# A change to a kernel

A Trainium2 kernel in raw Bass. Each change is traced through the code before it is run; then its result is given, and at the end why.

## The inputs

From the reference program:

~~~python
kernel_name = 'mk_gnn_preln_d2_gnn_r32_00f11a'
~~~

The reference program's inputs, by name, type and shape:

~~~text
x: float32 [3125, 256]
src: int32 [53125]
dst: int32 [53125]
edge_attr_64: float32 [53125, 64]
edge_weight: float32 [53125]
L0_gnn_w1: float32 [64, 256]
L0_gnn_b1: float32 [256]
L0_gnn_w2: float32 [256, 256]
L0_gnn_b2: float32 [256]
L0_gnn_ln_w: float32 [256]
L0_gnn_ln_b: float32 [256]
L0_gnn_wq: float32 [256, 256]
L0_gnn_bq: float32 [256]
L0_gnn_wk: float32 [256, 256]
L0_gnn_bk: float32 [256]
L0_gnn_wv: float32 [256, 256]
L0_gnn_bv: float32 [256]
L0_gnn_wo: float32 [256, 256]
L0_gnn_bo: float32 [256]
L0_gnn_gate: float32 [1]
L1_gnn_W: float32 [256, 256]
L1_gnn_a_l: float32 [1, 4, 64]
L1_gnn_a_r: float32 [1, 4, 64]
~~~

## The kernel

This version passes the check below. Parts that the changes do not touch are left out, as marked.

~~~python
from contextlib import ExitStack
import numpy as np
import concourse.bass as bass
from concourse import mybir
ALU = mybir.AluOpType
ACT = mybir.ActivationFunctionType
AX = mybir.AxisListType
DVE = mybir.EngineType.DVE
PE = mybir.EngineType.PE
ACT_ENGINE = mybir.EngineType.Activation
F32 = mybir.dt.float32
BF16 = mybir.dt.bfloat16
I32 = mybir.dt.int32
P = 128
# ... lines 15 to 21 left out
FRONT = 32
class Step:
    def __init__(self, k, u, unroll, total):
        self.k, self.u, self.unroll, self.total = k, u, unroll, total
    def back(self, d):
        return Step(self.k, self.u - d, self.unroll, self.total)
    @property
    def n(self):
        return self.k * self.unroll + self.u
    def real(self):
        return not isinstance(self.k, int) or 0 <= self.n < self.total
    def end(self):
        return isinstance(self.k, int) and self.n == self.total - 1
    def first(self, count):
        return isinstance(self.k, int) and self.n < count
    def slot(self, ring):
        return self.u % ring
    def turn(self, ring):
        return self.k * (self.unroll // ring) + self.u // ring
def run(eng, total, unroll, lag, body):
    head = min(-(-(lag + max(unroll, 4)) // unroll), total // unroll)
    tail = total // unroll
    def turn(k, steps):
        for u in range(steps):
            body(Step(k, u, unroll, total))
    for k in range(head):
        turn(k, unroll)
    if tail > head:
        with eng.Fori(head, tail) as k:
            turn(k, unroll)
    for k in range(tail, -(-(total + lag) // unroll)):
        turn(k, min(unroll, total + lag - k * unroll))
def gnn_kernel(nc, x, src, dst, edge_attr_64, edge_weight, w1, b1, w2, b2, ln_w, ln_b, wq, bq, wk, bk,
               wv, bv, wo, bo, gate, W, a_l, a_r, out):
    N, H = x.shape
    E, RBF = edge_attr_64.shape
    NH0 = 8
    HD0 = H // NH0
    _, NH1, HD1 = a_l.shape
    HE = HD1 + 1
    NT = -(-N // P)
# ... lines 63 to 65 left out
    CC = NBLK * COLS
# ... lines 67 to 69 left out
    GJ = 2
    GE = GJ * P
    NG = (E + NT * (GE - 1)) // GE
    NG = -(-NG // 4) * 4
    NS = NG * GE
    MINUSED = -(-E // GE)
    REC = H + 4
    KVX = 3 * H
    HR = NH1 * HE
    HP = HR + NH1
    ROW1 = HP + 3 * NH1 // 2
    SKIP = 65536.0
    BG = 4
    NB = NG // BG
    ME = BG + 1
    PARTS = 3 * NH1
# ... lines 86 to 93 left out
    RT = NG * GJ // 4
# ... lines 95 to 99 left out
    rows_dram = nc.dram_tensor("sorted_rows", [NG * GJ, P], BF16, kind="Internal").ap()
    with ExitStack() as ctx:
        def sb(name, shape, dt=F32):
            return ctx.enter_context(nc.sbuf_tensor(name, shape, dt))
        def sem(name):
            return ctx.enter_context(nc.semaphore(name))
        iota1 = sb("iota1", [P, P])
        iota_g = sb("iota_g", [P, NG])
        row_no = sb("row_no", [P, 1])
        ident = sb("ident", [P, P])
        ident_b = sb("ident_b", [P, P], BF16)
        minus_b = sb("minus_b", [P, P], BF16)
# ... lines 112 to 127 stand in the diff
        gate_bc = sb("gate_bc", [P, 1])
        xs = sb("xs", [P, NT, H])
        hq = sb("hq", [P, NT, H])
        mv = sb("mv", [P, NT, 2])
        rstd = sb("rstd", [P, NT])
        nmr = sb("nmr", [P, NT])
# ... lines 134 to 139 left out
        acc0 = work[:, 0:NT * H].rearrange("p (t n) -> p t n", t=NT)
# ... lines 141 to 150 left out
        gt_f = sb("gt_f", [P, NG])
        gt_i = sb("gt_i", [P, FRONT + NG + 24], I32)
# ... lines 153 to 156 left out
        meta_s = sb("meta_s", [P, NG, GJ, 2])
        arena_n = 13056
        arena = sb("arena", [P, arena_n])
# ... lines 160 to 184 left out
        before = carve(CC + 4)
# ... lines 186 to 193 left out
        recB = carve(8 * GJ * REC).rearrange("p (s c n) -> p s c n", s=8, c=GJ)
# ... lines 195 to 197 left out
        prod = carve(GJ * H).rearrange("p (c n) -> p c n", c=GJ)
        msgP = carve(2 * GJ * H).rearrange("p (s c n) -> p s c n", s=2, c=GJ)
        msgA = carve(2 * GJ * H).rearrange("p (s c n) -> p s c n", s=2, c=GJ)
# ... lines 201 to 226 left out
        assert 5 * BE <= NT * H
        idxB = sb("idxB", [P, 8, GJ], I32)
        srcB = sb("srcB", [P, 8, GJ])
        behind = NT * (H + NH1 * HE)
        oneh = work[:, behind:behind + 8 * GJ * P].rearrange("p (s c n) -> p s c n", s=8, c=GJ)
        behind += 8 * GJ * P
# ... lines 233 to 244 stand in the diff
        zz = sb("zz", [P, BG + 1, NH1])
        hmx = sb("hmx", [P, 2, ME, 2, 3, NH1])
        hmx_high = hmx.rearrange("p s e m q h -> p (s e m q h)").bitcast(BF16).rearrange(
            "p (s e n t) -> p s e n t", s=2, e=ME, t=2)[:, :, :, :, 1]
        hl_high = hl.rearrange("p t q h -> p (t q h)").bitcast(BF16).rearrange(
            "p (t q h u) -> p t q h u", t=NT, q=3, u=2)[:, :, :, :, 1]
# ... lines 251 to 262 left out
        ps = ctx.enter_context(nc.psum_tensor("ps", [P, 8, 512], F32))
        tr = (ps[:, 0, 0:2 * P], ps[:, 7, 0:2 * P])
        trh = ps[0:PARTS, 0, :]
        agg1 = (ps[:, 5, 0:NH1 * HE], ps[:, 7, 0:NH1 * HE])
        S = {}
        def s(name):
            if name not in S:
                S[name] = sem(name)
            return S[name]
# ... lines 272 to 280 stand in the diff
            _, values = nc.values_load_multi_w_load_instructions(
                gt_i[0:1, bass.ds(k * 16 + (FRONT - lag + 8 * half), 8)], engines=(eng,), min_val=0, max_val=NT - 1,
                skip_runtime_bounds_check_because="the table's values are bounded by the minimum with NT - 1")
            return values
        def rows_in(r):
            return s(f"kvx_in{r}") if r < 8 else s(f"scattered{r - 8}")
        def rows_bc_in(r):
            return s(f"rec_in{r}")
        ROWS_BC = 16 * (NG // 8)
        def rows_base(r):
            return 32 * (NG // 8) if r < 8 else 16 * 4 * (QUADS // 8)
        def tile_at(q, d):
            i = q - NODE_AT - d
            return i // 3 if i >= 0 and i % 3 == 0 and i // 3 < NT else None
        def slot_tile(q, point):
            b = 4 * (q - SLOT_AT) + point - 2
# ... lines 297 to 302 stand in the diff
            return rows[:, st.slot(4), :].rearrange("p (h d) -> p h d", d=HE)[:, :, 0:HD1]
        def msg1(st):
            r = st.slot(8)
            return msg1_low[:, r, :, :] if r < 4 else msg1_high[:, r - 4, :, :]
        def kvx_g(st):
            r = st.slot(8)
            return kvx_low[:, r, :, :] if r < 4 else kvx_high[:, r - 4, :, :]
# ... lines 310 to 312 left out
        def _(sp):
# ... lines 314 to 325 left out
            for half in range(2):
                sp.dma_start(w1_sb[half * RBF:(half + 1) * RBF, :], w1[:, :]).then_inc(s("mw_in"), 16)
# ... lines 328 to 332 left out
            sp.dma_start(b2_bc[:, :], row_bc(b2, H)).then_inc(s("mw_in"), 16)
# ... lines 334 to 339 left out
            sp.dma_start(rec_dram[MINUSED * GE:NS, :].rearrange("(g p j) n -> p g (j n)", p=P, j=GJ),
                         zrows[:, :].unsqueeze(1).to_broadcast([P, NG - MINUSED, GJ * REC])).then_inc(s("zeroed"), 16)
# ... lines 342 to 344 left out
            def zero_pads(t):
                g = sp.value_load(zg_i[0:1, bass.ds(t, 1)], min_val=0, max_val=NG + NT - 1)
                sp.dma_start(rec_dram[bass.ds(g * GE, GE), :].rearrange("(p j) n -> p (j n)", j=GJ),
# ... lines 348 to 355 left out
            for t, v in ((lnw_bc, ln_w), (lnb_bc, ln_b), (bo_bc, bo)):
# ... lines 357 to 361 left out
            sp.dma_start(gate_bc[:, :], row_bc(gate, 1)).then_inc(s("w_in"), 16)
# ... lines 363 to 382 left out
                    load_rbf(q // 4 + 1)
                if tile_at(q, 4) is not None:
                    store_kvx(tile_at(q, 4))
            for r in range(8):
                sp.wait_ge(s(f"scattered{r}"), 16 * 4 * (QUADS // 8))
            def load_rec(st):
                if not st.first(8):
                    sp.wait_ge(s("msgP_ready"), st.n - 7)
                sp.dma_start(recB[:, st.slot(8), :, :].rearrange("p c n -> p (c n)"),
                             rec_dram[bass.ds(st.n * GE, GE), :].rearrange("(p j) n -> p (j n)", j=GJ)).then_inc(
                                 s(f"rec_in{st.slot(8)}"), 16)
            run(sp, NG, 8, 0, load_rec)
            def store_row1(st):
                i = st.n
                sp.wait_ge(s("row1_ready"), i + 1)
                rows = NLAST if isinstance(i, int) and i == NT - 1 else P
                sp.dma_start(row1_dram[bass.ds(i * P, rows), 0:HR], row1[0:rows, st.slot(4), :]).then_inc(
# ... lines 400 to 402 left out
            run(sp, NT, 4, 0, lambda st: store_row1(st) if st.real() else None)
# ... lines 404 to 408 left out
            def load_rows(st):
                if not st.real():
                    return
                if not st.first(4):
                    sp.wait_ge(s("pen"), st.n - 3)
                sp.dma_start(rows_bc[:, st.slot(4), :],
                             rows_dram[bass.ds(st.n * (BG * GJ), BG * GJ), :].rearrange(
                                 "c e -> (c e)").partition_broadcast(P)).then_inc(rows_bc_in(st.slot(4)), 16)
            run(sp, NB, 4, 0, load_rows)
# ... lines 418 to 425 left out
        def _(pool):
# ... lines 427 to 434 left out
            pool.iota(iota_g[:, :], [[1, NG]], base=0, channel_multiplier=0,
                      allow_small_or_imprecise_dtypes=True).then_inc(s("iota"), 1)
            pool.memset(ones[:, :], 1.0).then_inc(s("const"), 1)
            pool.memset(gt_i[:, :], 0).then_inc(s("gt_fill"), 1)
# ... lines 439 to 446 left out
            for q in range(QUADS):
                pool.wait_ge(s("rows_cut"), q + 1)
                alone(pool)
                for c in range(4):
                    pool.indirect_dma_start(
                        rec_dram[:, :], bass.IndirectOffsetOnAxis(ap=pos_i[:, 4 * q + c:4 * q + c + 1], axis=0),
# ... lines 453 to 458 left out
            def last_row(st, ring):
                return row_n if st.first(ring) else row_last
            def gather0(st):
                pool.wait_ge(s("idxB_ready"), st.n + 1)
                if not st.first(8):
# ... lines 464 to 466 left out
                for j in range(GJ):
                    pool.indirect_dma_start(
                        kvx_g(st)[:, j, :], None, kvx_dram[:, :],
                        bass.IndirectOffsetOnAxis(ap=idxB[:, st.slot(8), j:j + 1], axis=0),
                        bounds_check=last_row(st, 8), oob_is_err=False).then_inc(
                            s(f"kvx_in{st.slot(8)}"), 16)
            run(pool, NG, 8, 0, gather0)
            pool.wait_ge(s("msgA_ready"), NG)
            pool.wait_ge(s("msgP_ready"), NG)
            pool.memset(acc1[:, :, :], 0.0).then_inc(s("acc1_zero"), 1)
            pool.memset(gmx[:, :, :, 0:1], -BIG).then_inc(s("acc1_zero"), 1)
            pool.wait_ge(s("acc0_done"), NG)
# ... lines 479 to 483 left out
            def products(st):
                i, r = st.n, st.slot(2)
                if not st.first(2):
# ... lines 487 to 491 left out
            run(pool, NT, 4, 0, lambda st: products(st) if st.real() else None)
# ... lines 493 to 496 left out
            def gather1(st):
# ... lines 498 to 501 left out
                if not st.first(16):
                    pool.wait_ge(s("msg1_ready"), st.n - 15)
                alone(pool)
                for j in range(GJ):
                    pool.indirect_dma_start(
                        row1_g[:, st.slot(16), j, :], None, row1_dram[:, :],
                        bass.IndirectOffsetOnAxis(ap=idxC[:, batch(st).slot(4), st.u % BG, j:j + 1], axis=0),
                        bounds_check=last_row(st, 16), oob_is_err=False).then_inc(
                            rows_in(st.slot(16)), 16)
            run(pool, NG, 16, 0, gather1)
        @block.scalar
        def _(act):
# ... lines 514 to 516 left out
            def relu_h(i):
                act.activation(hq[:, i, :], xs[:, i, :], ACT.Relu, bias=nmr[:, i:i + 1],
                               scale=rstd[:, i:i + 1]).then_inc(s("h_ready"), 1)
            def norm(i):
                if i >= 4:
                    act.wait_ge(s(f"kvx_out{i % 4}"), 16 * (i // 4))
                act.activation(kvx_st[:, i % 4, 2 * H:3 * H], hq[:, i, :], ACT.Identity, bias=nmr[:, i:i + 1],
# ... lines 524 to 530 left out
            for q in range(QUADS + 2):
# ... lines 532 to 534 left out
                if 0 <= n < QUADS:
# ... lines 536 to 539 left out
                    for m in range(2):
                        act.activation(hidT[:, n % 2, m, :, :], ps[:, bank:bank + 2, m * 256:m * 256 + 256],
                                       ACT.Silu, bias=b1_sb[:, m:m + 1]).then_inc(s("hidT"), 1)
                c = q - 2
                if c >= 0:
                    act.wait_ge(s("metaA_ready"), c + 1)
                    for t in range(2):
                        act.wait_ge(s("recA_ready"), 2 * c + t + 1)
                        for i in (2 * t, 2 * t + 1):
                            row = recA[:, c % 8, i, :]
                            ins = act.activation(row[:, 0:H], row[:, 0:H], ACT.Copy, scale=row[:, H:H + 1])
                    ins.then_inc(s("rows_cut"), 1)
# ... lines 552 to 565 left out
            def one_hot_away(st, src_ready, away_ready):
                act.wait_ge(src_ready, st.n + 1)
                for j in range(GJ):
                    act.activation(away[:, st.slot(2), j, :], iota1[:, :], ACT.Abs, bias=srcB[:, st.slot(8), j:j + 1],
                                   scale=-1.0).then_inc(away_ready, 1)
            def one_hot_near(st, away_ready, made, used):
                act.wait_ge(away_ready, 2 * st.n + 2)
                if not st.first(8):
                    act.wait_ge(used, st.n - 7)
                act.activation(oneh[:, st.slot(8), :, :], away[:, st.slot(2), :, :], ACT.Relu, bias=1.0,
                               scale=-1.0).then_inc(made, 1)
            def layer0(f):
                if f.real():
                    r8 = f.slot(8)
                    act.wait_ge(s(f"rec_in{r8}"), 16 * f.turn(8) + 16)
                    if not f.first(8):
                        act.wait_ge(s(f"kvx_in{r8}"), 32 * f.turn(8))
                    act.copy(idxB[:, r8, :], recB[:, r8, :, H + 2]).then_inc(s("idxB_ready"), 1)
                    act.copy(srcB[:, r8, :], recB[:, r8, :, H + 1]).then_inc(s("srcB_ready"), 1)
# ... lines 585 to 599 stand in the diff
                    one_hot_near(st, s("away0"), s("oneh0"), s("agg0_ready"))
                c = st.back(1)
                if c.real():
                    act.wait_ge(s("oneh_tr0"), c.n + 1)
                    if not c.first(2):
                        act.wait_ge(s("qe_ready"), c.n - 1)
                    r = c.slot(2)
                    act.copy(onehT[:, r, :, :], tr[r].rearrange("p (c e) -> p c e", c=GJ)).then_inc(s("onehT0"), 1)
                a = st.back(3)
# ... lines 609 to 615 stand in the diff
            run(act, NG, 8, 7 + AHEAD, layer0)
            def copy_aT(st):
                act.wait_ge(s("a_tr"), st.n + 1)
                if not st.first(2):
                    act.wait_ge(s("wo_mm"), st.n - 1)
                act.copy(aT[:, st.slot(2), :, :], tr[st.slot(2)].rearrange(
                    "p (c e) -> p c e", c=2)).then_inc(s("aT"), 1)
            run(act, NT, 2, 0, lambda st: copy_aT(st) if st.real() else None)
# ... lines 624 to 628 left out
            def node1(st):
                if st.real():
                    i, r = st.n, st.slot(2)
                    if not st.first(2):
                        act.wait_ge(s("h2_tr"), i - 1)
                    act.activation(h2[:, r, :], xs[:, bass.ds(i, 1), :].rearrange("p a n -> p (a n)"), ACT.Relu,
                                   bias=nmr[:, bass.ds(i, 1)], scale=rstd[:, bass.ds(i, 1)]).then_inc(s("h2"), 1)
                b = st.back(1)
                if b.real():
                    act.wait_ge(s("h2_tr"), b.n + 1)
                    if not b.first(2):
# ... lines 640 to 642 left out
                c = st.back(2)
                if c.real():
                    act.wait_ge(s("w_mm"), c.n + 1)
                    if not c.first(4):
# ... lines 647 to 650 left out
            run(act, NT, 4, 2, node1)
            act.wait_ge(s("meta_s"), NG)
# ... lines 653 to 656 left out
            def indices(f):
                if not f.first(4):
                    act.wait_ge(s("hrT_mm"), f.n * (BG // 2) - 3 * (BG // 2))
                    act.wait_ge(s("gmax"), f.n * BG - 3 * BG)
                m = meta_s[:, bass.ds(f.n * BG, BG), :, :]
                act.copy(idxC[:, f.slot(4), :, :], m[:, :, :, 1]).then_inc(s("idxC_ready"), 1)
                act.copy(srcC[:, f.slot(4), :, :], m[:, :, :, 0]).then_inc(s("srcC_ready"), 1)
            for i in range(2):
                indices(Step(0, i, 4, NB))
            def layer1(st):
                g, b = st.u % BG, batch(st)
                if g == 0:
                    f = b.back(-2)
                    if f.real():
                        indices(f)
                    if b.real():
                        act.wait_ge(rows_bc_in(b.slot(4)), ROWS_BC + 16 * b.turn(4) + 16)
                        if not b.first(2):
                            act.wait_ge(s("hr_mm"), BG * b.n - BG)
                        act.activation(pen[:, b.slot(2), :], rows_bc[:, b.slot(4), :], ACT.Abs, bias=far_row[:, 0:1],
                                       scale=BIG).then_inc(s("pen"), 1)
                        act.wait_ge(s("pen"), b.n + 1)
                        if not b.first(4):
                            act.wait_ge(s("hm_mm"), b.n - 3)
                        act.activation(onehT1[:, b.slot(4), :], pen[:, b.slot(2), :], ACT.Relu, bias=1.0,
# ... lines 682 to 684 left out
                d = st.back(17)
                if d.real():
                    act.wait_ge(s("agg1_ready"), d.n + 1)
                    to = acc1[:, bass.ds(act_tiles[17][st.u % 8], 1), :].rearrange("p a n -> p (a n)")
                    if d.u % BG == BG - 1 and not d.end():
                        k = batch(d).back(-1)
                        act.wait_ge(s("mscale"), k.n + 1)
                        for h in range(NH1):
                            ins = act.activation(to[:, h * HE:(h + 1) * HE], agg1[d.slot(2)][:, h * HE:(h + 1) * HE],
                                                 ACT.Copy, scale=mscale[:, k.slot(2), h:h + 1])
                        ins.then_inc(s("acc1_done"), 1)
                    else:
                        act.copy(to, agg1[d.slot(2)]).then_inc(s("acc1_done"), 1)
                c = st.back(2)
                if c.u % 2 == 0 and c.real():
                    act.wait_ge(s("hrT_mm"), pair(c).n + 1)
                    if not c.first(4):
                        act.wait_ge(s("hr_mm"), c.n - 2)
                    act.copy(hrT[0:PARTS, pair(c).slot(2), :], trh).then_inc(s("hrT"), 1)
                h = st.back(4)
                if h.real():
                    act.wait_ge(s("srcC_ready"), batch(h).n + 1)
                    act.activation(away[:, h.slot(2), 0, :], iota1[:, :], ACT.Abs,
                                   bias=srcC[:, batch(h).slot(4), h.u % BG, 0:1], scale=-1.0).then_inc(s("away1"), 1)
                    act.wait_ge(s("away1"), h.n + 1)
                    if not h.first(16):
                        act.wait_ge(s("msg1_used"), h.n - 15)
                    act.activation(oneh1[:, h.slot(16), 0, :], away[:, h.slot(2), 0, :], ACT.Relu, bias=1.0,
# ... lines 713 to 715 left out
                o = st.back(2)
                if o.real():
                    own, ob = hl[:, bass.ds(act_tiles[2][st.u % 8], 1), :, :], batch(o)
                    if o.u % BG == 0:
                        if not ob.first(2):
                            act.wait_ge(s("hm_mm"), ob.n - 1)
                        act.copy(hmx[:, ob.slot(2), 0:2, 0, :, :], own.to_broadcast([P, 2, 3, NH1])).then_inc(
# ... lines 723 to 726 left out
                e = b.back(2)
                if g == 3 and e.real():
                    r = e.slot(2)
                    act.wait_ge(s("em"), e.n + 1)
                    if not e.first(2):
                        act.wait_ge(s("msg1_ready"), BG * e.n - BG)
                    act.activation(ew[:, r, :, :], em[:, r, :, :], ACT.Exp).then_inc(s("exp1"), 1)
                    act.wait_ge(s("mdiff"), e.n + 1)
                    act.activation(mscale[:, r, :], mdiff[:, r, :], ACT.Exp,
                                   scale=same[:, bass.ds(e.n, 1)]).then_inc(s("mscale"), 1)
            run(act, NG, 16, 17, layer1)
        @block.vector
        def _(dve):
            made = [0]
            def link(ins):
                made[0] += 1
                ins.then_inc(s("chain"), 1)
# ... lines 744 to 759 left out
            link(dve.reduce_sum(selcol[:, :], ident[:, 0:PARTS].rearrange("p (a h) -> p h a", h=NH1), axis=AX.X))
# ... lines 761 to 763 left out
            def tile(t, i):
                return t[:, bass.ds(i, 1), :].rearrange("p a n -> p (a n)")
            def aggregate(turn):
                dve.wait_ge(s("row_stats"), turn * NT)
                for i in range(NT):
                    ins = dve.bn_aggr(mv[:, i, :], st6[:, i, :])
                link(ins)
# ... lines 771 to 774 left out
            def rstds(n):
                dve.wait_ge(s("std"), n)
                link(dve.reciprocal(rstd[:, :], rstd[:, :]))
# ... lines 778 to 788 left out
            dve.tensor_scalar(meta_in[:, :, 3], cut_in[:, :], float(HD0) ** -0.5, None, ALU.mult).then_inc(s("meta_in"), 1)
            for b in range(NT):
                ins = dve.tensor_scalar(oh[:, b, :], tile_f[:, :], float(b), None, ALU.is_equal)
            ins.then_inc(s("oh"), 1)
            dve.wait_ge(s("oh"), 1)
            steps = [0]
            def step(ins):
                steps[0] += 1
                ins.then_inc(s("slot_steps"), 1)
                return steps[0]
            def count():
# ... lines 800 to 814 left out
            def offsets():
# ... lines 816 to 821 left out
                dve.tensor_scalar(spare, iota_g[:, 0:NT], float(NG), None, ALU.add)
# ... lines 823 to 842 left out
            def tile_table():
                dve.wait_ge(s("cnt_mm"), 3)
                dve.wait_ge(s("gt_fill"), 1)
                dve.tensor_copy(gt_f[:, :], ps[:, 7, 0:NG]).then_inc(s("gt_ready"), 1)
                dve.tensor_scalar(gt_i[:, FRONT:FRONT + NG], ps[:, 7, 0:NG], float(NT - 1), None, ALU.min).then_inc(
                    s("gt_ready"), 1)
            def affine(i):
                xn = kvx_st[:, i % 4, 2 * H:3 * H]
                dve.wait_ge(s("xn_norm"), i + 1)
                dve.tensor_tensor(xn, xn, lnw_bc[:, :], ALU.mult).then_inc(s("xn_w"), 1)
                dve.tensor_tensor(xs[:, i, :], xs[:, i, :], hq[:, i, :], ALU.add).then_inc(s("xh"), 1)
                dve.wait_ge(s("xn_w"), i + 1)
                dve.tensor_tensor(xn, xn, lnb_bc[:, :], ALU.add).then_inc(s("xn_ready"), 1)
# ... lines 856 to 864 left out
            for q in range(QUADS + 2):
# ... lines 866 to 871 left out
                if q == 0:
                    count()
# ... lines 874 to 888 left out
                for t in range(2):
                    if c >= 0:
                        dve.wait_ge(s("row_mm"), 2 * c + t + 1)
                        dve.tensor_tensor(recA[:, c % 8, 2 * t:2 * t + 2, 0:H],
                                          ps[:, 5 + t, :].rearrange("p (c n) -> p c n", c=2),
                                          b2_bc[:, :].unsqueeze(1).to_broadcast([P, 2, H]),
# ... lines 895 to 926 left out
                if q == ACC0_AT:
                    dve.memset(acc0[:, :, :], 0.0).then_inc(s("acc0_zero"), 1)
            for r in range(8):
                dve.wait_ge(s(f"scattered{r}"), 16 * 4 * (QUADS // 8))
            dve.wait_ge(s("acc0_zero"), 1)
            def heads(v):
# ... lines 933 to 981 stand in the diff
                    i = st.n
                    dve.wait_ge(s("wo_mm"), i + 1)
                    dve.tensor_tensor(tile(xs, i), tile(xs, i), ps[:, 1 + st.slot(2), 0:H], ALU.add).then_inc(s("x1"), 1)
                st = st.back(1)
                if st.real():
                    dve.wait_ge(s("x1"), st.n + 1)
                    dve.bn_stats(tile(st6, st.n), tile(xs, st.n)).then_inc(s("row_stats"), 1)
            run(dve, NT, 4, 1, node1)
# ... lines 990 to 992 left out
            def node2(st):
                a, b = st, st.back(1)
# ... lines 995 to 1008 left out
                if b.real():
                    dve.wait_ge(s("har"), b.n + 1)
                    dve.reduce_sum(hrp[:, bass.ds(b.n, 1), 0:NH1].rearrange("p a n -> p (a n)"),
                                   har[:, r, :].rearrange("p (h d) -> p h d", d=HD1), axis=AX.X).then_inc(
                                       s("hr_ready"), 1)
                    dve.wait_ge(s("hal"), b.n + 1)
                    dve.reduce_sum(hl[:, bass.ds(b.n, 1), 0, :].rearrange("p a n -> p (a n)"), hal[:, r, :].rearrange("p (h d) -> p h d", d=HD1),
                                   axis=AX.X).then_inc(s("hl_ready"), 1)
            dve.wait_ge(s("row1_fill"), 5)
            run(dve, NT, 4, 1, node2)
# ... lines 1019 to 1041 left out
            link(dve.tensor_tensor(apart[:, :, :, :], gt_y[:, :, :].unsqueeze(3).to_broadcast([P, NB, ME, ME]),
                                   gt_x[:, :, :].unsqueeze(2).to_broadcast([P, NB, ME, ME]), ALU.not_equal))
            link(dve.tensor_scalar(apart[:, :, :, :], apart[:, :, :, :], -NEW, None, ALU.mult))
            link(dve.memset(apart[:, :, 0, 1:ME], -FAR))
            def top(b, last):
                r = b.slot(2)
                dve.wait_ge(s("gmax"), last.n + 1)
                dve.tensor_tensor(seen[:, :, :, :], gmx[:, r, :, :].unsqueeze(2).to_broadcast([P, NH1, ME, ME]),
                                  apart[:, bass.ds(b.n, 1), :, :].to_broadcast([P, NH1, ME, ME]),
                                  ALU.add).then_inc(s("seen"), 1)
                dve.wait_ge(s("seen"), b.n + 1)
                dve.reduce_max(mfw[:, :, :], seen[:, :, :, :], axis=AX.X).then_inc(s("mfw"), 1)
                dve.wait_ge(s("mfw"), b.n + 1)
                dve.wait_ge(s("hl_set"), last.n + 1)
                if not b.first(2):
# ... lines 1057 to 1070 left out
                if not b.first(2):
# ... lines 1072 to 1075 left out
            def layer1(st):
                g, b = st.u % BG, batch(st)
                if st.real():
                    if g == 0:
                        dve.wait_ge(s("srcC_ready"), b.n + 1)
                    if not st.first(16):
# ... lines 1082 to 1086 left out
                    dve.reduce_max(gmx[:, b.slot(2), :, 1 + g],
                                   ps[:, bank:bank + 2, :].rearrange("p c (h e) -> p (c h) e", h=2),
                                   axis=AX.X).then_inc(s("gmax"), 1)
                e = b.back(1)
                if g == 2 and e.real():
# ... lines 1092 to 1095 left out
                    dve.reduce_sum(hme.rearrange("p c m h -> p (c m) h"),
                                   spread.rearrange("p c m h q -> p (c m) h q"), axis=AX.X).then_inc(s("hm_sum"), 1)
# ... lines 1098 to 1106 left out
                    if not e.first(2):
                        dve.wait_ge(s("exp1"), e.n - 1)
                    dve.tensor_scalar(em[:, r, :, :], es[:, :, :], 0.0, None, ALU.min).then_inc(s("em"), 1)
                m = st.back(8)
                if m.real():
# ... lines 1112 to 1114 left out
                    if not m.first(8):
                        dve.wait_ge(s("msg1_used"), m.n - 7)
                    dve.tensor_tensor(msg1(m).rearrange("p c (h d) -> p c h d", d=HE),
                                      row1_g[:, m.slot(16), :, 0:HR].rearrange("p c (h d) -> p c h d", d=HE),
                                      ew[:, batch(m).slot(2), GJ * gm:GJ * gm + GJ, :].unsqueeze(3).to_broadcast(
# ... lines 1120 to 1122 left out
            run(dve, NG, 16, 8, layer1)
            dve.wait_ge(s("acc1_done"), NG)
            accv = acc1.rearrange("p t (h d) -> p t h d", d=HE)
            link(dve.tensor_scalar(den[:, :, :], accv[:, :, :, HD1], TINY, None, ALU.add))
            link(dve.reciprocal(den[:, :, :], den[:, :, :]))
            spans = [(i, min(i + 4, NT)) for i in range(0, NT, 4)]
            def scale(i, j):
                v = accv[:, i:j, :, 0:HD1]
                dve.tensor_tensor(v, v, den[:, i:j, :].unsqueeze(3).to_broadcast([P, j - i, NH1, HD1]),
# ... lines 1132 to 1140 left out
        def _(pe):
# ... lines 1142 to 1155 left out
            def hidden(n):
# ... lines 1157 to 1160 left out
                for m in range(2):
                    for half in range(2):
                        rows = slice(half * RBF, (half + 1) * RBF)
                        ins = pe.matmul(ps[:, 1 + 2 * r + half, m * 256:m * 256 + 256],
                                        w1_sb[rows, m * P:(m + 1) * P],
                                        rbfT[rows, r, :, :].rearrange("p c e -> p (c e)"), start=True, stop=True)
                ins.then_inc(s("hid_mm"), 1)
            def rows_of(n, t):
# ... lines 1169 to 1173 left out
                for half in range(2):
                    for m in range(2):
                        ins = pe.matmul(ps[:, 5 + t, half * H:(half + 1) * H],
                                        hidT[:, r, m, half, t * P:(t + 1) * P], w2_sb[:, m, :],
                                        start=m == 0, stop=m == 1)
                ins.then_inc(s("row_mm"), 1)
            def count():
                pe.wait_ge(s("ident"), 6)
                pe.wait_ge(s("oh"), 1)
                for b in range(NT):
                    ins = pe.matmul(ps[0:NT, 5, 0:CC], one_col[:, NT - 1 - b:2 * NT - 1 - b], oh[:, b, :],
                                    start=b == 0, stop=b == NT - 1)
                ins.then_inc(s("cnt_mm"), 1)
# ... lines 1187 to 1194 left out
            def slots_of(b):
# ... lines 1196 to 1200 left out
                pe.matmul(ps[:, 7, 0:CC], both[0:32 + NT, b:b + 1].to_broadcast([32 + NT, P]),
# ... lines 1202 to 1209 left out
            def project(i, part):
# ... lines 1211 to 1215 left out
                for k in range(2):
                    ins = pe.matmul(ps[:, 7, 0:c.stop - c.start], xnT[:, i % 2, k, :], wqkv[:, k, c],
                                    start=k == 0, stop=k == 1)
                ins.then_inc(s("qkv_mm"), 1)
            for q in range(QUADS + 2):
                if q < QUADS:
                    feature_transposes(q)
                if q == 0:
                    count()
# ... lines 1225 to 1236 left out
                if q == GT_AT:
                    pe.wait_ge(s("cnt_ready"), 5)
                    pe.wait_ge(s("slot_steps"), NT)
                    pe.matmul(ps[:, 7, 0:NG], ones[0:NT, :], ended[0:NT, :], start=True, stop=True).then_inc(
# ... lines 1241 to 1253 left out
            def one_hot_T(st, made, copied, done):
                n, r, r8 = st.n, st.slot(2), st.slot(8)
                pe.wait_ge(made, n + 1)
                if not st.first(2):
                    pe.wait_ge(copied, n - 1)
                transposes(r, oneh[:, r8, 0, :], oneh[:, r8, 1, :], done)
            def layer0(st):
# ... lines 1261 to 1276 stand in the diff
                                        stop=j == GJ - 1)
                    ins.then_inc(s("agg0_ready"), 1)
# ... lines 1279 to 1285 stand in the diff
                    for j in range(GJ):
                        ins = pe.matmul(ps[:, 1 + r, j * H:(j + 1) * H], onehT[:, r, j, :],
                                        hq[:, bass.ds(t, 1), :].rearrange("p a n -> p (a n)"), start=True, stop=True)
                    ins.then_inc(s("qe_ready"), 1)
            q_tiles = {}
            run(pe, NG, 8, 7, layer0)
            pe.wait_ge(s("acc0_done"), NG)
            def proj(src_of, tr_ready, copied, tr_done, w, mm_done, bank_free):
                def body(st):
                    if st.real():
# ... lines 1296 to 1298 left out
                        if not st.first(2):
# ... lines 1300 to 1302 left out
                    st = st.back(1)
                    if st.real():
                        i, r = st.n, st.slot(2)
                        pe.wait_ge(copied, i + 1)
                        if not st.first(2):
                            pe.wait_ge(bank_free, i - 1)
                        for c in range(2):
                            ins = pe.matmul(ps[:, 1 + r, 0:H], aT[:, r, c, :], w[:, c, :], start=c == 0,
                                            stop=c == 1)
                        ins.then_inc(mm_done, 1)
# ... lines 1313 to 1315 left out
            def transpose_acc(st):
                i = st.n
                return acc0[:, i, 0:P], acc0[:, i, P:2 * P]
            pe.wait_ge(s("meta_s"), NG)
            row_no_s = meta_s.rearrange("p g c n -> p (g c) n")[:, :, 0]
            for q in range(4):
                ins = pe.transpose(ps[0:RT, 3, q * P:(q + 1) * P], row_no_s[:, q * RT:(q + 1) * RT], ident[:, :])
            ins.then_inc(s("rows_mm"), 1)
            body = proj(transpose_acc, None, s("aT"), s("a_tr"), wo_sb, s("wo_mm"), s("x1"))
            for i in range(NT + 1):
                body(Step(i // 2, i % 2, 2, NT))
            pe.wait_ge(s("x1"), NT)
            run(pe, NT, 4, 1, proj(h2_of, s("h2"), s("h2T"), s("h2_tr"), W_sb, s("w_mm"), s("h2c")))
# ... lines 1329 to 1331 left out
            def layer1(st):
                if st.u % 2 == 0 and st.real():
                    if not st.first(2):
                        pe.wait_ge(s("hrT"), pair(st).n)
                    for g in range(2):
                        r16 = st.slot(16) + g
                        pe.wait_ge(rows_in(r16), rows_base(r16) + 32 * st.turn(16) + 32)
                        for j in range(GJ):
                            c = (g * GJ + j) * P
                            ins = pe.matmul(trh[:, c:c + P], row1_g[:, r16, j, HP:ROW1].bitcast(BF16),
                                            ident_b[:, :], start=True, stop=True)
                    ins.then_inc(s("hrT_mm"), 1)
                b = st.back(3)
                e = batch(b).back(1)
                if b.real():
# ... lines 1347 to 1349 left out
                    if not b.first(2):
# ... lines 1351 to 1353 left out
                    for half in range(2):
                        pe.matmul(ps[:, bank + half, :].rearrange("p (h e) -> p h e", h=2), minus_b[:, :],
                                  mask.unsqueeze(1).to_broadcast([P, 2, GJ * P]), start=True, stop=False)
                        for h in range(2):
                            ins = pe.matmul(ps[:, bank + half, h * GJ * P:(h + 1) * GJ * P],
# ... lines 1359 to 1361 left out
                    ins.then_inc(s("hr_mm"), 1)
                if b.u % BG == 1 and e.real():
                    pe.wait_ge(s("onehT1"), e.n + 1)
                    pe.wait_ge(s("hm_ready"), e.n + 1)
                    if not e.first(1):
                        pe.wait_ge(s("hm_sum"), e.n)
                    for c in range(BG * GJ):
                        ins = pe.matmul(ps[:, 6, c * 2 * PARTS:(c + 1) * 2 * PARTS],
                                        onehT1[:, e.slot(4), c * P:(c + 1) * P],
                                        hmx_high[:, e.slot(2), 1 + c // GJ, :], start=True, stop=True)
                    ins.then_inc(s("hm_mm"), 1)
                if st.u % 8 == 0:
                    pe_tiles[15] = tiles16(PE, st.k, 15, st.u // 8)
                d = st.back(15)
                if d.real():
# ... lines 1377 to 1379 left out
                    if not d.first(2):
                        pe.wait_ge(s("acc1_done"), n - 1)
                    for j in range(GJ):
                        ins = pe.matmul(agg1[r], oneh1[:, r16, j, :], msg1(d)[:, j, :],
                                        start=j == 0, stop=False)
                    ins.then_inc(s("msg1_used"), 1)
                    if not d.first(1):
                        pe.wait_ge(s("acc1_done"), n)
                    pe.matmul(agg1[r], ident[:, :],
                              acc1[:, bass.ds(pe_tiles[15][st.u % 8], 1), :].rearrange("p a n -> p (a n)"),
                              start=False, stop=True).then_inc(s("agg1_ready"), 1)
            pe_tiles = {}
            run(pe, NG, 16, 15, layer1)
def run8(eng, total, body):
    for u in range(8):
        body(0, u)
    with eng.Fori(1, total // 8 - 1) as k:
# ... lines 1397 to 1417 left out
~~~

## The check

Each version is built for the chip and then run in the instruction-level simulator with its race detector on. The run must end, and the outputs must be finite and agree with the reference within bounds. A version can fail by a data race, a semaphore race, a deadlock, NaN or inf, wrong values, a read of memory that it has not written, or a refusal by the build. The simulator fills memory that was never written with NaN and refuses most reads of bytes that still belong to an earlier tile.

## Change 1, to the kernel above

~~~diff
--- before.py
+++ after.py
@@ -112,16 +112,14 @@
         far_row = sb("far_row", [P, 1])
         upper = sb("upper", [P, P])
         ones = sb("ones", [P, P])
-        w1_sb = sb("w1_sb", [P, H])
+        mlp_only = sb("mlp_only", [P, 4, H])
+        w1_sb, b2_bc, lnw_bc, lnb_bc = (mlp_only[:, i, :] for i in range(4))
         w2_sb = sb("w2_sb", [P, 2, H])
         wqkv = sb("wqkv", [P, 2, KVX])
         wo_sb = sb("wo_sb", [P, 2, H])
         W_sb = sb("W_sb", [P, 2, H])
         b1_sb = sb("b1_sb", [P, 2])
         bqkv = sb("bqkv", [P, KVX])
-        b2_bc = sb("b2_bc", [P, H])
-        lnw_bc = sb("lnw_bc", [P, H])
-        lnb_bc = sb("lnb_bc", [P, H])
         bo_bc = sb("bo_bc", [P, H])
         al_bc = sb("al_bc", [P, H])
         ar_bc = sb("ar_bc", [P, H])
@@ -233,12 +231,12 @@
         onehT = work[:, behind:behind + 2 * GJ * P].rearrange("p (s c n) -> p s c n", s=2, c=GJ)
         away = sb("away", [P, 2, GJ, P])
         ended = away.rearrange("p r c n -> p (r c n)")[:, 0:NG]
-        sc = sb("sc", [P, 2, GJ, NH0])
-        smax = sb("smax", [P, 2, GJ])
-        pe_ = sb("pe_", [P, 2, GJ, NH0])
-        psum_ = sb("psum_", [P, 2, GJ])
-        prec = sb("prec", [P, GJ])
-        attn = sb("attn", [P, GJ, NH0])
+        sc = sb("sc", [P, 4, GJ, NH0])
+        smax = sb("smax", [P, 4, GJ])
+        pe_ = sb("pe_", [P, 4, GJ, NH0])
+        psum_ = sb("psum_", [P, 4, GJ])
+        prec = sb("prec", [P, 2, GJ])
+        attn = sb("attn", [P, 2, GJ, NH0])
         gmx = sb("gmx", [P, 2, NH1, ME])
         seen = sb("seen", [P, NH1, ME, ME])
         mfw = sb("mfw", [P, NH1, ME])
@@ -272,9 +270,9 @@
         block = ctx.enter_context(nc.Block())
         def alone(eng):
             eng.sem_inc(s("waited"), 1)
-        def tiles_of(eng, k, lag, count=8):
+        def tiles_of(eng, k, lag, first):
             _, values = nc.values_load_multi_w_load_instructions(
-                gt_i[0:1, bass.ds(k * 8 + (FRONT - lag), count)], engines=(eng,), min_val=0, max_val=NT - 1,
+                gt_i[0:1, bass.ds(k * 8 + (FRONT - lag + first), 4)], engines=(eng,), min_val=0, max_val=NT - 1,
                 skip_runtime_bounds_check_because="the table's values are bounded by the minimum with NT - 1")
             return values
         def tiles16(eng, k, lag, half):
@@ -297,6 +295,11 @@
             return b if 0 <= b < NT else None
         def batch(st):
             return Step(st.k, st.u // BG, 16 // BG, NB)
+        def pair0(st):
+            return Step(st.k, st.u // 2, 4, NG // 2)
+        def msgP_of(st):
+            r = st.slot(4)
+            return msgP[:, r, :, :] if r < 2 else mlp_only[:, 2 * r - 4:2 * r - 2, :]
         def pair(st):
             return Step(st.k, st.u // 2, 8, NG // 2)
         def heads_of(rows, st):
@@ -585,15 +588,15 @@
                     act.copy(meta_s[:, bass.ds(f.n, 1), :, :].rearrange("p a c n -> p (a c) n"),
                              recB[:, r8, :, H + 1:H + 3]).then_inc(s("meta_s"), 1)
                 st = f.back(AHEAD)
-                e = st.back(4)
-                if e.real():
+                if st.u % 2 and st.back(4).real():
+                    e = pair0(st.back(4))
                     act.wait_ge(s("sc_ready"), e.n + 1)
                     if not e.first(2):
                         act.wait_ge(s("attn"), e.n - 1)
-                    r = e.slot(2)
-                    for j in range(GJ):
-                        ins = act.activation(pe_[:, r, j, :], sc[:, r, j, :], ACT.Exp, bias=smax[:, r, j:j + 1],
-                                             accum_out=psum_[:, r, j:j + 1])
+                    for r in (st.back(5).slot(4), st.back(4).slot(4)):
+                        for j in range(GJ):
+                            ins = act.activation(pe_[:, r, j, :], sc[:, r, j, :], ACT.Exp, bias=smax[:, r, j:j + 1],
+                                                 accum_out=psum_[:, r, j:j + 1])
                     ins.then_inc(s("exp0"), 1)
                 if st.real():
                     one_hot_away(st, s("srcB_ready"), s("away0"))
@@ -609,7 +612,7 @@
                 if a.real():
                     act.wait_ge(s("qk_sum"), a.n + 1)
                     for j in range(GJ):
-                        v = sc[:, a.slot(2), j, :]
+                        v = sc[:, a.slot(4), j, :]
                         ins = act.activation(v, v, ACT.Copy, scale=recB[:, a.slot(8), j, H + 3:H + 4])
                     ins.then_inc(s("qk_cut"), 1)
             act.wait_ge(s("gt_ready"), 2)
@@ -933,49 +936,58 @@
                 return v.rearrange("p c (h d) -> p c h d", d=HD0)
             tiles = {}
             def layer0(st):
-                a, b, c = st.back(3), st.back(4), st.back(6)
+                a, b, m, c = st.back(3), st.back(4), st.back(5), st.back(7)
+                both_in = st.u % 2 == 0
                 if a.real():
-                    ra, na = a.slot(2), a.n
+                    ra, na = a.slot(4), a.n
+                    if not a.first(1):
+                        dve.wait_ge(s("qk_sum"), na)
                     dve.wait_ge(s("qe_ready"), na + 1)
                     dve.wait_ge(s(f"kvx_in{a.slot(8)}"), 32 * a.turn(8) + 32)
-                    dve.tensor_tensor(prod[:, :, :], ps[:, 1 + ra, :].rearrange("p (c n) -> p c n", c=GJ),
+                    dve.tensor_tensor(prod[:, :, :], ps[:, 1 + a.slot(2), :].rearrange("p (c n) -> p c n", c=GJ),
                                       kvx_g(a)[:, :, 0:H], ALU.mult).then_inc(s("qk"), 1)
                 if b.real():
-                    rb, nb = b.slot(2), b.n
-                    v_b = kvx_g(b)[:, :, H:2 * H]
-                    if not b.first(2):
-                        dve.wait_ge(s("agg0_ready"), nb - 1)
-                    dve.tensor_tensor(msgP[:, rb, :, :], recB[:, b.slot(8), :, 0:H], kvx_g(b)[:, :, 2 * H:3 * H],
+                    if not b.first(4):
+                        dve.wait_ge(s("agg0_ready"), b.n - 3)
+                    dve.tensor_tensor(msgP_of(b), recB[:, b.slot(8), :, 0:H], kvx_g(b)[:, :, 2 * H:3 * H],
                                       ALU.mult).then_inc(s("msgP_ready"), 1)
-                if st.u == 0:
-                    tiles[6] = tiles_of(DVE, st.k, 6)
+                if st.u % 4 == 0:
+                    tiles[7] = tiles_of(DVE, st.k, 7, st.u)
                 if a.real():
                     dve.wait_ge(s("qk"), na + 1)
                     dve.reduce_sum(sc[:, ra, :, :], heads(prod), axis=AX.X).then_inc(s("qk_sum"), 1)
-                if b.real():
-                    dve.wait_ge(s("exp0"), nb + 1)
-                    dve.reciprocal(prec[:, :], psum_[:, rb, :]).then_inc(s("prec"), 1)
+                if not both_in and b.real():
+                    e = pair0(b)
+                    re = m.slot(4)
+                    dve.wait_ge(s("exp0"), e.n + 1)
+                    dve.reciprocal(prec[:, :, :], psum_[:, re:re + 2, :]).then_inc(s("prec"), 1)
                 if c.real():
-                    acc = tile(acc0, tiles[6][st.u])
-                    if not b.real():
+                    acc = tile(acc0, tiles[7][st.u % 4])
+                    if not m.real():
                         dve.wait_ge(s("acc0_done"), c.n)
                     dve.wait_ge(s("agg0_ready"), c.n + 1)
                     dve.tensor_tensor(acc, acc, ps[:, 3 + c.slot(2), 0:H], ALU.add).then_inc(s("acc0_done"), 1)
-                if b.real():
-                    dve.wait_ge(s("prec"), nb + 1)
-                    dve.scalar_tensor_tensor(attn[:, :, :], pe_[:, rb, :, :], gate_bc[:, 0:1],
-                                             prec[:, :].unsqueeze(2).to_broadcast([P, GJ, NH0]),
+                if not both_in and b.real():
+                    dve.wait_ge(s("prec"), e.n + 1)
+                    dve.scalar_tensor_tensor(attn.rearrange("p s c h -> p (s c) h"),
+                                             pe_[:, re:re + 2, :, :].rearrange("p s c h -> p (s c) h"),
+                                             gate_bc[:, 0:1], prec.rearrange("p s c -> p (s c)").unsqueeze(
+                                                 2).to_broadcast([P, 2 * GJ, NH0]),
                                              ALU.mult, ALU.mult).then_inc(s("attn"), 1)
-                if b.real():
-                    dve.wait_ge(s("attn"), nb + 1)
-                    dve.tensor_tensor(heads(msgA[:, rb, :, :]), heads(v_b),
-                                      attn[:, :, :].unsqueeze(3).to_broadcast([P, GJ, NH0, HD0]),
+                if m.real():
+                    if not both_in:
+                        dve.wait_ge(s("attn"), pair0(m).n + 1)
+                    if not m.first(2):
+                        dve.wait_ge(s("agg0_ready"), m.n - 1)
+                    dve.tensor_tensor(heads(msgA[:, m.slot(2), :, :]), heads(kvx_g(m)[:, :, H:2 * H]),
+                                      attn[:, m.slot(2), :, :].unsqueeze(3).to_broadcast([P, GJ, NH0, HD0]),
                                       ALU.mult).then_inc(s("msgA_ready"), 1)
-                if a.real():
+                if both_in and a.real():
+                    r0 = b.slot(4)
                     dve.wait_ge(s("qk_cut"), na + 1)
-                    dve.tensor_reduce(smax[:, ra, :], sc[:, ra, :, :], AX.X, ALU.max, negate=True).then_inc(
-                        s("sc_ready"), 1)
-            run(dve, NG, 8, 7, layer0)
+                    dve.tensor_reduce(smax[:, r0:r0 + 2, :], sc[:, r0:r0 + 2, :, :], AX.X, ALU.max,
+                                      negate=True).then_inc(s("sc_ready"), 1)
+            run(dve, NG, 8, 8, layer0)
             dve.wait_ge(s("xhb"), NT)
             def node1(st):
                 if st.real():
@@ -1261,16 +1273,16 @@
                 a = st.back(1)
                 if a.real():
                     one_hot_T(a, s("oneh0"), s("onehT0"), s("oneh_tr0"))
-                if st.u == 0:
-                    q_tiles[2] = tiles_of(PE, st.k, 2)
-                c = st.back(5)
+                if st.u % 4 == 0:
+                    q_tiles[2] = tiles_of(PE, st.k, 2, st.u)
+                c = st.back(6)
                 if c.real():
                     n, r, r8 = c.n, c.slot(2), c.slot(8)
                     pe.wait_ge(s("msgP_ready"), n + 1)
                     if not c.first(2):
                         pe.wait_ge(s("acc0_done"), n - 1)
                     for j in range(GJ):
-                        pe.matmul(ps[:, 3 + r, 0:H], oneh[:, r8, j, :], msgP[:, r, j, :], start=j == 0, stop=False)
+                        pe.matmul(ps[:, 3 + r, 0:H], oneh[:, r8, j, :], msgP_of(c)[:, j, :], start=j == 0, stop=False)
                     pe.wait_ge(s("msgA_ready"), n + 1)
                     for j in range(GJ):
                         ins = pe.matmul(ps[:, 3 + r, 0:H], oneh[:, r8, j, :], msgA[:, r, j, :], start=False,
@@ -1279,7 +1291,7 @@
                 b = st.back(2)
                 if b.real():
                     n, r = b.n, b.slot(2)
-                    t = q_tiles[2][st.u]
+                    t = q_tiles[2][st.u % 4]
                     pe.wait_ge(s("onehT0"), n + 1)
                     if not b.first(2):
                         pe.wait_ge(s("qk"), n - 1)
~~~

### Trace

1. Hunks, in the diff's order.
 - `mlp_only` [P,4,H] replaces four separate [P,H] tensors: `w1_sb`, `b2_bc`, `lnw_bc`, `lnb_bc`.
 - `sc`, `smax`, `pe_`, `psum_` go from 2 to 4 slots; `prec`, `attn` from 1 to 2.
 - `tiles_of` loads 4 table values from `first` instead of 8.
 - `pair0` and `msgP_of` are added; `msgP` slots 2 and 3 lie in `mlp_only`.
 - ACT `layer0`: one Exp round per pair, semaphore `exp0` counts pairs; qk_cut uses `sc` slot(4).
 - DVE `layer0`: msgA moves to back(5), the accumulate to back(7), softmax steps work on pairs, lag becomes 8; `sc_ready`, `prec`, `attn` count pairs.
 - PE `layer0`: tile loads in fours, aggregate at back(6), `msgP_of` operands.

2. Space and shapes. The four weights keep their bytes. The widened buffers add 128+16+128+16+8+64 = 360 bytes a partition, which is small. `mlp_only[:, 2*r-4:2*r-2, :]` is [P,2,H] for r = 2, 3, the shape of `msgP[:, r, :, :]`. It is an F32 SBUF operand for VectorE's write and for the matmul's moving read, so it is legal for both.

3. Does the first msgP write into slot 2 (n = 2) meet a late reader of `w1_sb` or `b2_bc`? The PE reads `w1_sb` before `hid_mm`; ACT makes `hidT` from that bank; the PE makes `row_mm`; DVE waits `row_mm`. `b2_bc` is read by DVE itself, and its result passes through `rows_cut` and the scatters, whose `scattered{r}` DVE waits for. `lnw_bc` and `lnb_bc` are read by DVE in `affine`, earlier in its own queue, which the Trainium skill describes as strict FIFO, so DVE's own wait for `qk` ≥ 1 at step 3 of `layer0` covers those reads before msgP(3) writes slot 3 at step 7. Their other uses, if any, are in lines left out. The shown readers are closed.

4. Tile tables. `gt_i[0:1, bass.ds(k*8 + (FRONT - lag + first), 4)]` with first = 0 or 4: at k=2, u=5, the load made at u=4 starts at table entry 16-7+4 = 13, and index 5 % 4 = 1 gives entry 14 = 21-7. At k=0 it starts at 32-7 = 25, inside the zeroed front. The PE with lag 2 works likewise.

5. Deadlock question, for pair e = (2e, 2e+1). DVE: sum of 2e+1 at step 2e+4, then wait `qk_cut` ≥ 2e+2, then `sc_ready`. ACT: qk_cut(2e+1) at its step 2e+4, Exp at 2e+5. DVE waits `exp0` ≥ e+1 at 2e+5, writes `attn`, and makes msgA(2e) at 2e+5 and msgA(2e+1) at 2e+6. PE aggregates 2e at step 2e+6, and DVE accumulates it at step 2e+7. The PE's qe(n) at step n+2 follows aggregate n-4, which needs msgA(n-4) from DVE step n+1, and DVE wants qe(n) at n+3. No cycle appears. The last accumulate is at step NG+6, inside lag 8; the PE's last aggregate is at NG+5, inside lag 7.

6. Slot reuse. `sc` slot of n is last read by the Exp of n-4. For n = 2e that is `exp0` of pair e-2, waited at DVE step 2e+1, before the write at 2e+3. `pe_` is guarded by `act.wait_ge(s("attn"), e.n - 1)`. The msgP slot is guarded by `agg0_ready` ≥ b.n-3, which is aggregate b.n-4. msgA is guarded by `agg0_ready` ≥ m.n-1. All close.

7. Who frees `recB`? SP's `load_rec` is printed whole: `if not st.first(8): sp.wait_ge(s("msgP_ready"), st.n - 7)`, then the DMA overwrites the complete slot, columns up to H+3. The readers of a slot include ACT: `act.activation(v, v, ACT.Copy, scale=recB[:, a.slot(8), j, H + 3:H + 4])`, which ends in `qk_cut`. SP never waits `qk_cut`, so msgP(n) must itself follow qk_cut(n).

8. Before the change this held. At DVE step 3, a.n = 0, the last block waited `qk_cut` ≥ 1 in every step, and msgP(0) came at step 4. `msgP_ready` = 1 therefore carried qk_cut(0).

9. After the change that wait is under `if both_in and a.real()`.
 - Step 3: `both_in` is False, a.n = 0, no `qk_cut` wait.
 - Step 4: a.n = 1 and b.n = 0; qk(1) is issued, then msgP(0) increments `msgP_ready` to 1. Only at the end of step 4 does DVE wait `qk_cut` ≥ 2.
 SP's load of n = 8 waits `msgP_ready` ≥ 1 and writes slot 0. ACT's qk_cut(0) reads `recB` slot 0, column H+3.

10. Does another chain put qk_cut(0) before msgP(0)? DVE's waits in `layer0` up to then, beside its own `qk` ≥ 1 and the earlier counts `qe_ready` ≥ 1 and `kvx_in0` ≥ 32 at step 3:
 - `qk_sum` ≥ 1 is its own; it enables qk_cut(0) but says nothing of its end.
 - `qe_ready` ≥ 2 rests on `onehT0` ≥ 2, ACT's step 2; qk_cut(0) is in ACT's step 3, behind it.
 - The PE by its step 3 has also transposed one-hot 2, made in ACT step 2.
 - `kvx_in1` rests on `idxB_ready` ≥ 2, from ACT iteration f = 1, earlier still than iteration 3+AHEAD.
 - `exp0` is not waited yet; `agg0_ready` is skipped by `b.first(4)`.
 Nothing orders them.

11. A middle trip, n = 18: msgP(18) is at DVE step 22. The newest ACT event known is `exp0` of pair (16,17), waited at DVE step 21 and issued in ACT step 21 before that step's qk_cut(18). The `qk_cut` wait at step 20 covers only 17. The load of n = 26 into slot 2 therefore lacks the order as well. For odd n, msgP(17) at step 21 follows the step-20 wait `qk_cut` ≥ 18, so only even n is open. The Trainium skill says the engines run in parallel and synchronise only through semaphores, so ACT being quick is no order.

12. Other `recB` readers: the `idxB`, `srcB` and `meta_s` copies at iteration f precede the one-hots on ACT's queue and are covered through `onehT0` by the time msgP(n) runs; msgP itself reads columns 0:H. Only the H+3 scale is exposed.

13. Forecast. The arithmetic, slots and waits for the pairs look consistent, and no hang was found. The fault met is the dropped per-step `qk_cut` wait, which had also kept `recB` until ACT finished scaling. The DMA of n = 8 against ACT's read for n = 0 is unordered on every schedule, even if timing usually keeps them apart and values right. The race detector is expected to report a data race on `recB`.

Verdict before the run: it fails with a data race (chance of passing: 12 in 100).

### Result

The version failed with a data race.

~~~text
RaceCondition: Single-core race (core 0)
WRITE(arena) without proper synchronization with prior op READ(arena) which is Activation instruction #735, but this WRITE is only synchronized with Activation instructions through #727. The current op is SDMA packets on HWDGE queue of SP (qSPDynamicHW) engines 0,1,2,3,4,5,6,7,8,9,10,11,12,13,14,15 (#119 on engine 0).
Prior Instruction I-3275 : ACT Activation wait:S[qk_sum]>=1 out=[dt.float32@sc_set:[[64, 128], [1, 8]]] in=[dt.float32@sc_set:[[64, 128], [1, 8]], 0, dt.float32@arena_set+259:[[13056, 128], [1, 1]], 0] func=ActivationFunctionType.Copy 
Current Instruction I-648 :  SP DMACopy out=[dt.float32@arena_set:[[13056, 128], [1, 520]], R64[SP_bcreg0_lo:SP_bcreg0_hi]] in=[dt.float32@sorted_edges_set:R[SP_tmp_646][[520, 128], [1, 520]], R64[SP_bcreg0_lo:SP_bcreg0_hi]] queue=qSPDynamicHW mode=Copy oob_is_err=True cce_op=AluOpType.bypass single_packet=False ant_dge_precooked=True  update:S[rec_in0]+=16
~~~

## Trying a fix

Step 9 found it. ACT #735 reads `arena_set+259`, column H+3 of `recB` slot 0, for n = 0; SP's I-648 refills the slot, updating `rec_in0`, ordered after ACT only through #727. `load_rec` needs the reader's own count, `qk_cut`, beside `msgP_ready`.

~~~diff
--- before.py
+++ after.py
@@ -392,4 +392,5 @@
                 if not st.first(8):
                     sp.wait_ge(s("msgP_ready"), st.n - 7)
+                    sp.wait_ge(s("qk_cut"), st.n - 7)
                 sp.dma_start(recB[:, st.slot(8), :, :].rearrange("p c n -> p (c n)"),
                              rec_dram[bass.ds(st.n * GE, GE), :].rearrange("(p j) n -> p (j n)", j=GJ)).then_inc(
~~~

The load of n = 8 waits for `qk_cut` ≥ 1, and each later load for the scaling of n - 8, for even and odd n alike. The original kernel carried that same order through `msgP_ready`, so no new cycle should arise with `AHEAD`, whose value is not printed. Only ACT increments `qk_cut`. The remaining risk is a second race among the pair buffers or in left-out gather waits that the first stop hid. Chance of passing: 85 in 100.

The patched version passed the check.

The pass confirms that the wait on `qk_cut` cures the race and that no second fault stopped this run; the patched version was not run on a chip. For odd n the wait is redundant, since `msgP_ready` already follows the scaling there. That ACT alone increments `qk_cut` is seen in printed lines only; left-out lines were guessed at.

## Why change 1 failed

The deciding rule is in the Trainium skill's overview: engines run in parallel, and semaphores alone order one against another. A refill must therefore follow every reader of its slot. Before the change, DVE's wait for the scaling at the end of one step came ahead of the message product in the next, so that product's count spoke for both readers. On a chip, a late ACT could scale by another edge's value (not run).

The trace in hindsight. Steps 7 to 9 decided it, and they hold. The pass of the patched version settles the doubts on deadlock, `mlp_only` reuse and slot reuse, in the simulator. Step 3 leaned on left-out lines for other uses of the weights, and step 10 on the left-out value of `AHEAD`.

To carry over. When a change drops a wait, moves it or makes it conditional, list every buffer reuse that was ordered through an increment issued after that wait, and check that each reuse still follows every earlier access to that buffer, through that increment or through another wait.
